# A change to a kernel

A Trainium2 kernel in Tile for eight cores. Each change is traced through the code before it is run; then its result is given, and at the end why.

## The inputs

From the reference program:

~~~python
kernel_name = 'mk_decoder_postln_d1_seqx_r4_422b66'
~~~

The reference program's inputs, by name, type and shape, before any split over the cores:

~~~text
x: bfloat16 [16, 128, 1024]
ctx_4096: bfloat16 [16, 128, 1024]
L0_attn_W_in: bfloat16 [4096, 1024]
L0_attn_conv_w: bfloat16 [2048, 4]
L0_attn_conv_b: bfloat16 [2048]
L0_attn_W_x: bfloat16 [96, 2048]
L0_attn_W_dt: bfloat16 [2048, 64]
L0_attn_b_dt: bfloat16 [2048]
L0_attn_A_log: bfloat16 [2048, 16]
L0_attn_D: bfloat16 [2048]
L0_attn_W_out: bfloat16 [1024, 2048]
L0_xattn_Wq: bfloat16 [512, 128]
L0_xattn_Wk: bfloat16 [512, 128]
L0_xattn_Wv: bfloat16 [512, 128]
L0_xattn_Wo: bfloat16 [128, 512]
L0_xattn_bo: bfloat16 [128]
L0_xattn_g: bfloat16 [1, 128, 1]
L0_ffn_router_w: bfloat16 [4, 1024]
L0_ffn_A: bfloat16 [4, 16, 1024]
L0_ffn_B: bfloat16 [4, 1024, 16]
~~~

## The kernel

This version passes the check below.

~~~python
import contextlib
import math
import concourse.bass as bass
import concourse.tile as tile
from concourse import mybir
from concourse.masks import make_identity
from concourse.kernels.custom_comms.operand import get_peer_info
from concourse.libnrt import ArmIdentity
BF = mybir.dt.bfloat16
F32 = mybir.dt.float32
ACT = mybir.ActivationFunctionType
ALU = mybir.AluOpType
AX = mybir.AxisListType
P = 128
H = 1024
DIN = 2048
KT = 16
N = 16
R = 64
NB = 2
HB = 8
def input_shard_spec():
    r = ("core_a", "core_b", "hbm")
    return {"x": (r, None, None), "ctx_4096": (r, None, None)}
def kernel(tc, ins, outs):
    nc = tc.nc
    pe, dve, act, pool, sp = nc.tensor, nc.vector, nc.scalar, nc.gpsimd, nc.sync
    with (
        tc.sbuf_pool(name="const", bufs=1) as cp,
        tc.psum_pool(name="psum", bufs=1) as pp,
    ):
        def st(shape, dt, name, tag=None, bufs=1):
            return cp.tile(shape, dt, name=name, tag=tag or name, bufs=bufs)
        def ps(tag, name, dt=F32, bufs=2):
            w = 512 if dt == F32 else 1024
            return pp.tile([P, w], dt, name=name, tag=tag, bufs=bufs)
        TAGS = {"pb": 2, "y": 1, "f": 1, "wo": 4}
        rot = {"any": [["pb", "wo", "f", "wo", "pb", "wo", "y", "wo"], 0],
               "pro": [["wo", "pb", "wo", "f", "wo", "pb", "wo"], 0],
               "fill": [["wo", "f", "wo", "wo", "wo"], 0],
               "f": [["f"], 0]}
        def rps(which, name, dt=F32):
            lst, k = rot[which]
            rot[which][1] += 1
            t = lst[k % len(lst)]
            return ps(t, name, dt, TAGS[t])
        E = mybir.EngineType
        ms = contextlib.ExitStack()
        ms.enter_context(tc.manual_schedule(engines={E.PE, E.DVE, E.Activation, E.Pool}))
        xT = st([P, HB, 256], BF, "xT")
        WkT = st([P, 1, 512], BF, "WkT")
        WqT = st([P, 1, 512], BF, "WqT")
        WoT = st([P, 4, P], BF, "WoT")
        ctxTt = st([P, NB, HB, P], BF, "ctxTt")
        ctxT = [ctxTt[:, b] for b in range(NB)]
        wxT = st([P, KT, 96], BF, "wxT")
        ctx = st([P, NB, H], BF, "ctx")
        wv = st([P, 4, P], BF, "wv")
        smallw = st([16, 6 * P], BF, "smallw")
        alog = st([16, P, N], BF, "alog", "dB")
        wdt = st([P, KT, R], BF, "wdt")
        wdtT = st([R + 1, DIN], BF, "wdtT")
        bo = st([P, 1], BF, "bo")
        gg = st([P, 1], BF, "gg")
        wbx = [st([P, HB, 1024], BF, f"wbx{i}", "win", 4) for i in range(2)]
        wbg = [st([P, HB, 1024], BF, f"wbg{i}", "win", 4) for i in range(2)]
        win = [wbx[i // 2][:, :, (i % 2) * 512:(i % 2) * 512 + 512] for i in range(4)]
        wing = [wbg[i // 2][:, :, (i % 2) * 512:(i % 2) * 512 + 512] for i in range(4)]
        x_in = ins["x"]
        W_in = ins["L0_attn_W_in"]
        tr = sp.dma_start_transpose
        act.dma_start(out=ctx[:], in_=ins["ctx_4096"][:, :, :].rearrange("b c n -> c b n"))
        act.dma_start(out=smallw[:, 0:512], in_=ins["L0_attn_conv_w"][:, :].rearrange("(k p) j -> k (p j)", p=P))
        act.dma_start(out=smallw[:, 512:640], in_=ins["L0_attn_conv_b"][:].rearrange("(k p) -> k p", p=P))
        act.dma_start(out=smallw[:, 640:768], in_=ins["L0_attn_D"][:].rearrange("(k p) -> k p", p=P))
        act.dma_start(out=alog[:], in_=ins["L0_attn_A_log"][:, :].rearrange("(k p) n -> k p n", p=P))
        act.dma_start(out=wdtT[R:R + 1, :], in_=ins["L0_attn_b_dt"][:].rearrange("(o d) -> o d", o=1))
        tr(out=WkT[:], in_=ins["L0_xattn_Wk"][:, :])
        tr(out=xT[:], in_=x_in[:, :, :].rearrange("b t h -> (b t) h"))
        for i in range(2):
            tr(out=wbx[0][:, :, i * 256:(i + 1) * 256], in_=W_in[i * 256:(i + 1) * 256, :])
        for i in range(1, 4):
            tr(out=win[i], in_=W_in[i * 512:(i + 1) * 512, :])
            if i == 1:
                tr(out=wxT[:], in_=ins["L0_attn_W_x"][:, :])
        sp.dma_start(out=wdt[:], in_=ins["L0_attn_W_dt"][:, :].rearrange("(k p) r -> p k r", p=P))
        for i in range(4):
            tr(out=wing[i], in_=W_in[DIN + i * 512:DIN + (i + 1) * 512, :])
            if i == 0:
                tr(out=WoT[:], in_=ins["L0_xattn_Wo"][:, :])
                for b in range(NB):
                    tr(out=ctxT[b], in_=ins["ctx_4096"][b, :, :])
                sp.dma_start(out=wv[:], in_=ins["L0_xattn_Wv"][:, :].rearrange("(k p) c -> p k c", p=P))
                sp.dma_start(out=bo[:], in_=ins["L0_xattn_bo"][:].rearrange("(o u) -> o u", u=1))
                sp.dma_start(out=gg[:], in_=ins["L0_xattn_g"][:, :, :].rearrange("a c u -> c (a u)"))
        tr(out=WqT[:], in_=ins["L0_xattn_Wq"][:, :])
        ident = st([P, P], BF, "ident")
        make_identity(nc, ident[:])
        ones = st([P, P], BF, "ones")
        dve.memset(ones[:], 1.0)
        c_mh = st([P, 8], F32, "c_mh")
        dve.memset(c_mh[:], -0.5)
        c_eps = st([P, 1], F32, "c_eps")
        dve.memset(c_eps[:], 1e-5)
        xpads = [st([P, 2, NB, P + 3], BF, f"xpad{i}") for i in range(3)]
        for i in range(3):
            dve.memset(xpads[i][:, :, :, 0:3], 0.0)
        onehot = st([32, 32, P], BF, "onehot", "kh")
        dve.memset(onehot[:], 0.0)
        pool.affine_select(out=onehot[:], in_=onehot[:], compare_op=ALU.not_equal, fill=1.0, base=0, pattern=[[-1, 32], [0, P]], channel_multiplier=1)
        hsel = st([P, 4, 8], BF, "hsel")
        dve.memset(hsel[:], 0.0)
        for k in range(4):
            for j in range(2):
                dve.memset(hsel[64 * j:64 * j + 64, k, 2 * k + j:2 * k + j + 1], 1.0)
        hselT = st([8, 512], BF, "hselT")
        nhselT = st([8, 512], BF, "nhselT")
        trilt = st([P, 4, 4], F32, "trilt")
        dve.memset(trilt[:], 0.0)
        for e in range(1, 4):
            dve.memset(trilt[:, e, 0:e], 1.0)
        NA = 2
        a_buf = [st([P, NB, N, P], BF, f"abuf{i}") for i in range(NA)]
        for i in range(NA):
            dve.memset(a_buf[i][:, :, :, 0:1], 0.0)
        tsT = st([R + 1, NB, P], BF, "tsT")
        dve.memset(tsT[R:R + 1, :, :], 1.0)
        mx2 = st([P, NB, 4, 2], F32, "mx2")
        kq = [(b, k, hf) for b in range(NB) for k in range(4) for hf in range(2)]
        def kmax():
            if kq:
                b, k, hf = kq.pop(0)
                pk = rps("pro", "kps")
                pe.matmul(pk[:], WkT[:, 0, k * P:(k + 1) * P], ctx[:, b, hf * 512:(hf + 1) * 512], start=True, stop=True)
                dve.tensor_reduce(mx2[:, b, k, hf:hf + 1], pk[:], AX.X, ALU.max)
        for _ in range(3):
            kmax()
        cvec = st([P, 6, KT], F32, "cvec")
        pt = rps("pro", "cvps", BF)
        for j in range(4):
            pe.transpose(pt[:, j * KT:(j + 1) * KT], smallw[:, 0:512].rearrange("k (p j) -> k j p", j=4)[:, j, :], ident[0:16, 0:16])
        for j in range(2):
            pe.transpose(pt[:, (4 + j) * KT:(5 + j) * KT], smallw[:, 512 + j * P:512 + (j + 1) * P], ident[0:16, 0:16])
        dve.tensor_copy(cvec[:].rearrange("p a b -> p (a b)"), pt[:, 0:6 * KT])
        for _ in range(4):
            kmax()
        nA = st([P, KT, N], F32, "nA")
        def neg_a():
            pt = rps("pro", "alps", BF)
            for n in range(N):
                pe.transpose(pt[:, n * KT:(n + 1) * KT], alog[:, :, n], ident[0:16, 0:16])
            act.activation(nA[:].rearrange("p k n -> p n k"), pt[:, 0:N * KT].rearrange("p (n k) -> p n k", n=N), ACT.Exp)
            act.preload_act_table_set("silu_and_others")
        u = st([P, KT, NB, P], BF, "u")
        cvd_t = st([P, 2, 2, 4, P], BF, "cvd_t", "gh")
        acc_t = st([P, 2, 2, NB, P], F32, "acc_t", "Cb")
        pssm = ps("y", "pssm", F32, 1)
        Dd = st([P, KT, P], BF, "Dd")
        convd = {}
        for s_ in range(1, 8, 2):
            convd[s_] = cvd_t[:, (s_ // 2) % 2]
        def build_convd(s_):
            for j in range(2):
                for jj in range(4):
                    pool.tensor_scalar(convd[s_][:, j, jj, :], ident[:], cvec[:, jj, 2 * s_ + j:2 * s_ + j + 1], None, ALU.mult)
        build_convd(1)
        build_convd(3)
        def ssm_mm(kt):
            for b in range(NB):
                pe.matmul(pssm[:, b * 96:(b + 1) * 96], u[:, kt, b, :], wxT[:, kt, :], start=(kt == 0 and b == 0), stop=(kt == KT - 1), skip_group_check=True)
        def in_proj(s_):
            pi = rps("pro", "inps")
            for j in range(2):
                kt = 2 * s_ + j
                for hb in range(HB):
                    pe.matmul(pi[:, j * 256:(j + 1) * 256], win[kt // 4][:, hb, (kt % 4) * P:(kt % 4 + 1) * P], xT[:, hb, :], start=(hb == 0), stop=(hb == HB - 1))
            act.activation(xpads[s_ % 3][:, :, :, 3:], pi[:].rearrange("p (k b t) -> p k b t", k=2, b=NB), ACT.Copy)
        def conv(s_):
            xpad = xpads[s_ % 3]
            if s_ % 2:
                pc = rps("pro", "cvps2")
                for j in range(2):
                    for jj in range(4):
                        pe.matmul(pc[:, j * 256:(j + 1) * 256], convd[s_][:, j, jj, :], xpad[:, j, :, jj:jj + P], start=(jj == 0), stop=(jj == 3))
                srcs = [pc[:, j * 256:(j + 1) * 256].rearrange("p (b t) -> p b t", b=NB) for j in range(2)]
                if s_ + 4 < 8:
                    build_convd(s_ + 4)
            else:
                acc = acc_t[:, (s_ // 2) % 2]
                for j in range(2):
                    kt = 2 * s_ + j
                    dve.tensor_scalar(acc[:, j], xpad[:, j, :, 0:P], cvec[:, 0, kt:kt + 1], None, ALU.mult)
                    for jj in range(1, 4):
                        dve.scalar_tensor_tensor(acc[:, j], xpad[:, j, :, jj:jj + P], cvec[:, jj, kt:kt + 1], acc[:, j], ALU.mult, ALU.add)
                srcs = [acc[:, j] for j in range(2)]
            for j in range(2):
                kt = 2 * s_ + j
                act.activation(u[:, kt, :, :], srcs[j], ACT.Silu, bias=cvec[:, 4, kt:kt + 1])
        def wdt_tr(g4):
            pt = rps("pro", "wdtps", BF)
            for j in range(8):
                pe.transpose(pt[0:R, j * P:(j + 1) * P], wdt[:, g4 * 8 + j, :], ident[:])
            dve.tensor_copy(wdtT[0:R, g4 * 1024:(g4 + 1) * 1024], pt[0:R, :])
        for s_ in range(8):
            in_proj(s_)
            if s_ == 0:
                neg_a()
            if s_ >= 1:
                conv(s_ - 1)
            kmax()
            if s_ == 2:
                kmax()
            if s_ >= 3:
                ssm_mm(2 * s_ - 6)
                ssm_mm(2 * s_ - 5)
        ssm_mm(10)
        ssm_mm(11)
        conv(7)
        act.preload_act_table_set("softplus")
        wdt_tr(0)
        ssm_mm(12)
        ssm_mm(13)
        wdt_tr(1)
        ssm_mm(14)
        ssm_mm(15)
        pool.tensor_scalar(nA[:], nA[:], -1.0, None, ALU.mult)
        for kt in range(KT):
            pool.tensor_scalar(Dd[:, kt, :], ident[:], cvec[:, 5, kt:kt + 1], None, ALU.mult)
        ssm = st([P, NB, 96], F32, "ssm")
        dve.tensor_copy(ssm[:].rearrange("p b c -> p (b c)"), pssm[:, 0:192])
        sq = st([P, NB, 96], F32, "sq")
        dve.tensor_tensor(sq[:], ssm[:], ssm[:], ALU.mult)
        ssq = st([P, 3, NB], F32, "ssq")
        rms = st([P, 3, NB], F32, "rms")
        dve.tensor_reduce(ssq[:, 0, :], sq[:, :, 0:R], AX.X, ALU.add)
        dve.tensor_scalar(ssq[:, 0, :], ssq[:, 0, :], 1.0 / R, 1e-6, ALU.mult, ALU.add)
        pool.tensor_tensor(rms[:, 0, :], ssq[:, 0, :], c_mh[:, 0:2], ALU.pow)
        dve.tensor_reduce(ssq[:, 1:3, :].rearrange("p a b -> p b a"), sq[:, :, R:96].rearrange("p b (a n) -> p b a n", a=2), AX.X, ALU.add)
        dve.tensor_scalar(ssq[:, 1:3, :], ssq[:, 1:3, :], 1.0 / N, 1e-6, ALU.mult, ALU.add)
        pool.tensor_tensor(rms[:, 1:3, :].rearrange("p a b -> p (a b)"), ssq[:, 1:3, :].rearrange("p a b -> p (a b)"), c_mh[:, 0:4], ALU.pow)
        tsn = st([P, NB, R], BF, "tsn")
        Bf = st([P, NB, N], BF, "Bf")
        Cf = st([P, NB, N], BF, "Cf")
        for b in range(NB):
            dve.tensor_scalar(tsn[:, b, :], ssm[:, b, 0:R], rms[:, 0, b:b + 1], None, ALU.mult)
        pt = rps("pro", "tsps", BF)
        for b in range(NB):
            pe.transpose(pt[0:R, b * P:(b + 1) * P], tsn[:, b, :], ident[:])
        dve.tensor_copy(tsT[0:R, :, :].rearrange("p b t -> p (b t)"), pt[0:R, 0:256])
        for b in range(NB):
            dve.tensor_scalar(Cf[:, b, :], ssm[:, b, R + N:96], rms[:, 2, b:b + 1], None, ALU.mult)
        for b in range(NB):
            dve.tensor_scalar(Bf[:, b, :], ssm[:, b, R:R + N], rms[:, 1, b:b + 1], None, ALU.mult)
        dt = st([P, KT, NB, P], BF, "dt")
        dtuT = {}
        dtu = [st([P, 2, NB, P], BF, f"dtu{k2}", "dtu", 8) for k2 in range(KT // 2)]
        Cb = st([P, NB, N, P], BF, "Cb")
        dB = st([P, NB, N, P], BF, "dB")
        CT = st([32, P], BF, "CT")
        def dt_part(k2):
            pd = rps("pro", "dtps")
            for j in range(2):
                kt = 2 * k2 + j
                pe.matmul(pd[:, j * 256:(j + 1) * 256], wdtT[:, kt * P:(kt + 1) * P], tsT[:].rearrange("p b t -> p (b t)"), start=True, stop=True)
            act.activation(dt[:, 2 * k2:2 * k2 + 2, :, :].rearrange("p k b t -> p (k b t)"), pd[:], ACT.Softplus)
        def dtu_mul(k2, eng):
            eng.tensor_tensor(dtu[k2][:], dt[:, 2 * k2:2 * k2 + 2, :, :], u[:, 2 * k2:2 * k2 + 2, :, :], ALU.mult)
        def dtu_tr(k2, eng, which="fill"):
            pt = rps(which, "dtuTps", BF)
            for b in range(NB):
                for j in range(2):
                    pe.transpose(pt[:, (b * 2 + j) * P:(b * 2 + j + 1) * P], dtu[k2][:, j, b, :], ident[:])
            dtuT[k2] = st([P, NB, 256], BF, f"dtuT{k2}", "dtuT", 3)
            o, i = dtuT[k2][:], pt[:, 0:512].rearrange("p (b d) -> p b d", b=2)
            if eng is act:
                act.activation(o, i, ACT.Copy)
            else:
                eng.tensor_copy(o, i)
        def build_dB(b, q):
            qs = slice(4 * q, 4 * q + 4)
            dve.tensor_tensor(dB[:, b, qs, :], ident[:].unsqueeze(1).to_broadcast([P, 4, P]), Bf[:, b, qs].unsqueeze(2).to_broadcast([P, 4, P]), ALU.mult)
        def build_Cb(b, q, eng):
            pc = rps("fill", "cbps")
            for n in range(4):
                pe.matmul(pc[:, n * P:(n + 1) * P], onehot[:, b * N + 4 * q + n, :], CT[:], start=True, stop=True)
            o = Cb[:, b, 4 * q:4 * q + 4, :].rearrange("p n t -> p (n t)")
            if eng is act:
                act.activation(o, pc[:], ACT.Copy)
            else:
                eng.tensor_copy(o, pc[:])
        def do_a(kt, n):
            act.activation(a_buf[kt % NA][:, :, n, 1:P], dt[:, kt, :, 1:P], ACT.Exp, scale=nA[:, kt, n:n + 1])
        dt_part(0)
        pt = rps("pro", "CTps", BF)
        pe.transpose(pt[0:32, 0:P], Cf[:].rearrange("p b n -> p (b n)"), ident[:])
        dve.tensor_copy(CT[:], pt[0:32, 0:P])
        dtu_mul(0, dve)
        build_dB(0, 0)
        for k2 in range(1, 8):
            dt_part(k2)
            if k2 == 3:
                dtu_tr(0, dve, "pro")
                build_dB(0, 1)
                build_dB(1, 0)
            if k2 < 7:
                dtu_mul(k2, pool)
        act.preload_act_table_set("exp_and_others")
        for n in range(4):
            do_a(0, n)
        build_Cb(0, 0, dve)
        build_dB(1, 1)
        for n in range(4, 8):
            do_a(0, n)
        build_Cb(0, 1, dve)
        early = {
            0: [lambda: build_Cb(1, 0, act), lambda: build_Cb(1, 1, act)],
            1: [lambda: build_dB(0, 2), lambda: build_Cb(0, 2, act)],
            2: [lambda: build_dB(0, 3), lambda: build_Cb(0, 3, dve)],
            3: [lambda: build_dB(1, 2), lambda: build_Cb(1, 2, act)],
            4: [lambda: build_dB(1, 3), lambda: build_Cb(1, 3, act)],
            5: [lambda: dtu_mul(7, dve)],
        }
        gth = {}
        gh = st([P, KT, NB, P], BF, "gh")
        MT = [st([P, 4, P], BF, f"MT{b}") for b in range(NB)]
        W2 = st([P, 8, P], BF, "W2")
        rAT = st([P, HB, 68], BF, "rAT")
        BTt = st([P, H], BF, "BT", "wxT")
        BT = BTt[0:R, :]
        gsc = st([P, 1], F32, "gsc")
        bog = st([P, 1], F32, "bog")
        bof = st([P, 1], F32, "bof")
        rA = st([P, H], BF, "rA", "wdt")
        Bn = st([P, HB, 4, 16], BF, "Bn")
        sp.dma_start(out=rA[0:64, :], in_=ins["L0_ffn_A"][:, :, :].rearrange("e r d -> (e r) d"))
        sp.dma_start(out=rA[64:68, :], in_=ins["L0_ffn_router_w"][:, :])
        for e in range(4):
            sp.dma_start(out=Bn[:, :, e, :], in_=ins["L0_ffn_B"][e, :, :].rearrange("(k p) r -> p k r", p=P))
        woutT = [st([P, KT, 512], BF, f"woutT{i}", "win", 4) for i in range(2)]
        for i in range(2):
            tr(out=woutT[i][:], in_=ins["L0_attn_W_out"][i * 512:(i + 1) * 512, :])
        def gate(k2):
            box = []
            def part(z):
                j, hh = z // 2, z % 2
                if z == 0:
                    box.append(rps("fill", "gtps"))
                pi = box[0]
                kt = 2 * k2 + j
                for hb in range(hh * 4, hh * 4 + 4):
                    pe.matmul(pi[:, j * 256:(j + 1) * 256], wing[kt // 4][:, hb, (kt % 4) * P:(kt % 4 + 1) * P], xT[:, hb, :], start=(hb == 0), stop=(hb == HB - 1))
                if z == 3:
                    act.activation(gh[:, 2 * k2:2 * k2 + 2, :, :].rearrange("p k b t -> p (k b t)"), pi[:], ACT.Copy, scale=0.5)
            return [lambda z=z: part(z) for z in range(4)]
        def gtanh(k2):
            gth[k2] = st([P, 512], BF, f"gth{k2}", "gth", 2)
            act.activation(gth[k2][:], gh[:, 2 * k2:2 * k2 + 2, :, :].rearrange("p k b t -> p (k b t)"), ACT.Tanh)
        def f_w2(o2_):
            pw = rps("fill", "w2ps")
            for k in range(4):
                pe.matmul(pw[:, k * P:(k + 1) * P], wv[o2_ * 64:o2_ * 64 + 64, k, :], WoT[o2_ * 64:o2_ * 64 + 64, k, :], start=True, stop=True)
            act.activation(W2[:].rearrange("p (k o) c -> p o k c", o=2)[:, o2_], pw[:].rearrange("p (k c) -> p k c", k=4), ACT.Copy)
        def f_misc():
            dve.tensor_scalar(gsc[:], gg[:], math.sqrt(128.0), None, ALU.mult)
            dve.tensor_tensor(bog[:], bo[:], gsc[:], ALU.mult)
            dve.tensor_copy(bof[:], bo[:])
            pt = rps("fill", "hselps", BF)
            for k in range(4):
                pe.transpose(pt[0:8, k * P:(k + 1) * P], hsel[:, k, :], ident[:])
            act.activation(hselT[:], pt[0:8, 0:512], ACT.Copy)
            act.activation(nhselT[:], pt[0:8, 0:512], ACT.Copy, scale=-1.0)
        def f_rA():
            pt = rps("f", "rAps", BF)
            for hb in range(HB):
                pe.transpose(pt[:, hb * 68:(hb + 1) * 68], rA[0:68, hb * P:(hb + 1) * P], ident[0:68, 0:68])
            act.activation(rAT[:].rearrange("p a b -> p (a b)"), pt[:, 0:HB * 68], ACT.Copy)
        def f_BT():
            pt = rps("f", "BTps", BF)
            for hb in range(HB):
                pe.transpose(pt[0:R, hb * P:(hb + 1) * P], Bn[:, hb, :, :].rearrange("p e r -> p (e r)"), ident[:])
            act.activation(BT, pt[0:R, :], ACT.Copy, scale=4.0)
        def ctx_items(b, wh):
            mxb = st([P, 4], BF, f"mxb{b}")
            nmx = st([1, 512], BF, f"nmx{b}", "nmx", 1)
            kh = st([P, HB, 512], BF, f"kh{b}", "kh")
            G = st([P, 512], BF, f"G{b}", "smallw", 1)
            rks = st([P, 4], F32, f"rks{b}")
            def f0():
                dve.tensor_tensor(mxb[:], mx2[:, b, :, 0], mx2[:, b, :, 1], ALU.max)
                pt = rps(wh, "mxps", BF)
                for k in range(4):
                    pe.transpose(pt[0:1, k * P:(k + 1) * P], mxb[:, k:k + 1], ident[:])
                act.activation(nmx[:], pt[0:1, 0:512], ACT.Copy, scale=-1.0)
            def f1(t8):
                pk = rps(wh, "khps")
                pe.matmul(pk[:], ctx[:, b, t8 * P:(t8 + 1) * P], WkT[:, 0, :], start=True, stop=False)
                pe.matmul(pk[:], ones[0:1, :], nmx[:], start=False, stop=True)
                act.activation(kh[:, t8, :], pk[:], ACT.Exp)
            box = []
            def f2(hh):
                if hh == 0:
                    box.append(rps(wh, "gps"))
                for t8 in range(hh * 4, hh * 4 + 4):
                    pe.matmul(box[0][:], ctxT[b][:, t8, :], kh[:, t8, :], start=(t8 == 0), stop=(t8 == 7))
                if hh == 1:
                    act.activation(G[:], box[0][:], ACT.Copy)
            def f3():
                pks = rps(wh, "ksps")
                for k in range(4):
                    for t8 in range(8):
                        pe.matmul(pks[:, k:k + 1], kh[:, t8, k * P:(k + 1) * P], ones[:, 0:1], start=(t8 == 0), stop=(t8 == 7))
                dve.reciprocal(rks[:], pks[:, 0:4])
                dve.tensor_scalar(rks[:], rks[:], 64 ** -0.5, None, ALU.mult)
            def f4():
                pm = rps(wh, "mps")
                for h in range(8):
                    k, o = h // 2, (h % 2) * 64
                    pe.matmul(pm[o:o + 64, k * P:(k + 1) * P], G[:, h * 64:(h + 1) * 64], W2[:, h, :], start=True, stop=True)
                for k in range(4):
                    act.activation(MT[b][:, k, :], pm[:, k * P:(k + 1) * P], ACT.Copy, scale=rks[:, k:k + 1])
            return [f0] + [(lambda t8=t8: f1(t8)) for t8 in range(8)] + [lambda: f2(0), lambda: f2(1), f3, f4]
        WO0 = 66
        ev = []
        for k2 in range(1, 8):
            ev.append((16 * k2 - 9, lambda k2=k2: dtu_tr(k2, act, "fill" if k2 < 5 else "f")))
        for k2 in range(8):
            for z, f in enumerate(gate(k2)):
                ev.append((5 + 7 * k2 + 1.75 * z, f))
            ev.append((16 * k2 + 11.5, lambda k2=k2: gtanh(k2)))
        for i_, f in enumerate([lambda: f_w2(0), lambda: f_w2(1), f_misc] + ctx_items(0, "fill")):
            ev.append((11 + 3 * i_, f))
        for i_, f in enumerate(ctx_items(1, "f") + [f_rA, f_BT]):
            ev.append((WO0 + 4 + 3.4 * i_ - (1.7 if i_ == 10 else 0), f))
        ev.sort(key=lambda z: z[0])
        yg = gh
        NU = KT * 8
        LAG = 5
        def unit(i):
            kt, w = i // 8, i % 8
            p, z = w // 2, w % 2
            hf, b = (p // 2, p % 2) if kt < KT - 1 else (p % 2, p // 2)
            return kt, hf, b, 2 * hf + z
        pbt, hct, wo = {}, {}, []
        ybank = ps("y", "ybank", F32, 1)
        xtok = st([P, NB, H], BF, "xtok", "wdtT")
        def do_b(i):
            kt, hf, b, q = unit(i)
            pbt[i] = ps("pb", "pbps", F32, 2)
            pe.matmul(pbt[i][:], dtuT[kt // 2][:, b, (kt % 2) * P:(kt % 2 + 1) * P], dB[:, b, 4 * q:4 * q + 4, :], start=True, stop=True)
        hbox = []
        def do_scan(i):
            kt, hf, b, q = unit(i)
            if i % 2 == 0:
                hbox.append(st([P, 1024], BF, "h", "h", 3))
            h = hbox[-1]
            z = i % 2
            dve.tensor_tensor_scan(h[:, z * 512:(z + 1) * 512], a_buf[kt % NA][:, b, 4 * q:4 * q + 4, :].rearrange("p n t -> p (n t)"), pbt.pop(i)[:], 0.0, ALU.mult, ALU.add)
            if z == 1:
                hc = st([P, 1024], BF, "hc", "hc", 4)
                if i >= NU - 4:
                    for zz in range(2):
                        dve.tensor_tensor(hc[:, zz * 512:(zz + 1) * 512], h[:, zz * 512:(zz + 1) * 512], Cb[:, b, 8 * hf + 4 * zz:8 * hf + 4 * zz + 4, :].rearrange("p n t -> p (n t)"), ALU.mult)
                else:
                    pool.tensor_tensor(hc[:], h[:], Cb[:, b, 8 * hf:8 * hf + 8, :].rearrange("p n t -> p (n t)"), ALU.mult)
                hct[i - 1] = hc[:, 0:512]
                hct[i] = hc[:, 512:1024]
        def ycols(kt, b):
            return (kt % 2) * 256 + b * P
        def do_nsum(i):
            kt, hf, b, q = unit(i)
            if i % 8 == 0:
                c = ycols(kt, 0)
                pe.matmul(ybank[:, c:c + 256], Dd[:, kt, :], u[:, kt, :, :], start=True, stop=False, skip_group_check=True)
            hc = hct.pop(i)
            c = ycols(kt, b)
            for n in range(4):
                pe.matmul(ybank[:, c:c + P], ident[:], hc[:, n * P:(n + 1) * P], start=False, stop=(q == 3 and n == 3), skip_group_check=True)
        def do_gate(kt, b0, nb, eng):
            t2 = st([P, 256], BF, "t2", "t2", 2)
            c = ycols(kt, b0)
            g0 = (kt % 2) * 256 + b0 * P
            dve.scalar_tensor_tensor(t2[:, 0:nb * P], gth[kt // 2][:, g0:g0 + nb * P], 1.0, ybank[:, c:c + nb * P], ALU.add, ALU.mult)
            eng.tensor_tensor(yg[:, kt, b0:b0 + nb, :].rearrange("p b t -> p (b t)"), t2[:, 0:nb * P], gh[:, kt, b0:b0 + nb, :].rearrange("p b t -> p (b t)"), ALU.mult)
        def wo_start():
            for b in range(NB):
                for hf in range(2):
                    t = ps("wo", f"wops{b}{hf}", F32, 4)
                    pe.matmul(t[:], ident[:], xtok[:, b, hf * 512:(hf + 1) * 512], start=True, stop=False)
                    wo.append(t)
        def wo_mm(kt, z):
            b, hf = z // 2, z % 2
            pe.matmul(wo[z][:], yg[:, kt, b, :], woutT[hf][:, kt, :], start=False, stop=(kt == KT - 1))
        wk = 0
        do_b(0)
        for i in range(NU):
            kt, w = i // 8, i % 8
            if i + 1 < NU:
                do_b(i + 1)
            do_scan(i)
            for f in early.pop(i, []):
                f()
            if kt == 0 and w < 2:
                for n in range(8 + 4 * w, 12 + 4 * w):
                    do_a(0, n)
            if kt + 1 < KT:
                do_a(kt + 1, 2 * w)
                do_a(kt + 1, 2 * w + 1)
            if 0 <= i - LAG < NU - 6:
                do_nsum(i - LAG)
            while ev and i >= ev[0][0]:
                ev.pop(0)[1]()
            if i == WO0 - 2:
                sp.dma_start(out=xtok[:], in_=x_in[:, :, :].rearrange("b t h -> t b h"))
            if w == LAG and kt >= 1:
                do_gate(kt - 1, 0, NB, pool)
            if i == WO0:
                wo_start()
            elif i > WO0:
                for _ in range(2 if i > NU - 8 else 1):
                    if wk // 4 <= (i - LAG - 2) // 8 - 1 and wk < 4 * (KT - 1):
                        wo_mm(wk // 4, wk % 4)
                        wk += 1
            if i == NU - 2:
                do_nsum(NU - 6)
                do_nsum(NU - 5)
        while ev:
            ev.pop(0)[1]()
        act.preload_act_table_set("natural_log_exp_and_others")
        L_ = KT - 1
        do_gate(L_, 0, 1, dve)
        while wk < 4 * (KT - 1):
            wo_mm(wk // 4, wk % 4)
            wk += 1
        wo_mm(L_, 0)
        wo_mm(L_, 1)
        for i in range(NU - 4, NU):
            do_nsum(i)
        def last_gate():
            do_gate(L_, 1, 1, dve)
            wo_mm(L_, 2)
            wo_mm(L_, 3)
        HF = [slice(0, 512), slice(512, 1024)]
        x12 = st([P, 4, H], BF, "x12", "dB")
        x1 = [x12[:, b, :] for b in range(NB)]
        x2 = [x12[:, 2 + b, :] for b in range(NB)]
        eT = [st([P, 4, H], BF, "eT0", "Cb"), st([P, 4, H], BF, "eT1", "u")]
        t8k = st([P, 4, H], BF, "t8k", "dt")
        o2t = st([P, 4, 2, 512], BF, "o2t", "kh")
        rnt = st([P, 4, 512], F32, "rnt", "abuf0")
        rrt = st([P, NB, H], F32, "rrt", "abuf1")
        def ln_stats(st6, src, hf):
            dve.bn_stats(st6[:, hf, :], src)
        def ln_scale(st6, b, tag):
            mv = st([P, 2], F32, f"mv{tag}{b}")
            dve.bn_aggr(mv[:], st6[:].rearrange("p a b -> p (a b)"))
            lv = st([P, 3], F32, f"lv{tag}{b}")
            act.activation(lv[:, 0:1], mv[:, 1:2], ACT.Ln, bias=c_eps[:, 0:1])
            act.activation(lv[:, 1:2], lv[:, 0:1], ACT.Exp, scale=-0.5)
            dve.tensor_scalar(lv[:, 2:3], mv[:, 0:1], lv[:, 1:2], -1.0, ALU.mult, ALU.mult)
            return mv, lv
        def ln_apply(lv, out_ap, src, eng, mv):
            if eng is act:
                act.activation(out_ap, src, ACT.Identity, bias=lv[:, 2:3], scale=lv[:, 1:2])
            else:
                dve.tensor_scalar(out_ap, src, mv[:, 0:1], lv[:, 1:2], ALU.subtract, ALU.mult)
        r2 = set()
        st6b = [st([P, 2, 6], F32, f"st6b{b}") for b in range(NB)]
        def ln1(b):
            st6 = st([P, 2, 6], F32, f"st6a{b}")
            for hf in range(2):
                ln_stats(st6, wo[b * 2 + hf][:], hf)
            mv, lv = ln_scale(st6, b, "a")
            yield
            for hf in range(2):
                ln_apply(lv, x1[b][:, HF[hf]], wo[b * 2 + hf][:], act if hf == 0 else dve, mv)
            yield
        def item(b, t8):
            pq = rps("any", "qps")
            nmax = st([P, 8], BF, f"nmax{b}{t8}", "nmax", 4)
            pe.matmul(pq[:], x1[b][:, t8 * P:(t8 + 1) * P], WqT[:, 0, :], start=True, stop=True, skip_group_check=True)
            dve.tensor_reduce(nmax[:], pq[:].rearrange("p (h d) -> p h d", h=8), AX.X, ALU.max)
            yield
            pt = rps("any", "mxT", BF)
            m = st([8, P], BF, f"m{b}{t8}", "m8", 4)
            pe.transpose(pt[0:8, 0:P], nmax[:], ident[:])
            act.activation(m[:], pt[0:8, 0:P], ACT.Copy)
            yield
            ee = st([P, 2, 512], BF, f"ee{b}{t8}", "h", 3)
            pe.matmul(pq[:], m[:], nhselT[:], start=False, stop=True, skip_group_check=True)
            act.activation(ee[:, 0, :], pq[:], ACT.Exp)
            yield
            rs = st([P, 2, 8], F32, f"rs{b}{t8}", "rs", 4)
            e3 = ee[:, 0, :].rearrange("p (h d) -> p h d", h=8)
            dve.tensor_reduce(rs[:, 0, :], e3, AX.X, ALU.add)
            dve.reciprocal(rs[:, 1, :], rs[:, 0, :])
            pool.tensor_tensor(ee[:, 1, :].rearrange("p (h d) -> p h d", h=8), e3, rs[:, 1, :].unsqueeze(2).to_broadcast([P, 8, 64]), ALU.mult)
            yield
            yield
            pt = rps("any", "eTps", BF)
            for k in range(4):
                pe.transpose(pt[:, k * P:(k + 1) * P], ee[:, 1, k * P:(k + 1) * P], ident[:])
            o, i_ = eT[b][:, :, t8 * P:(t8 + 1) * P], pt[:, 0:512].rearrange("p (k n) -> p k n", k=4)
            if t8 % 2 == 0:
                act.activation(o, i_, ACT.Copy)
            else:
                dve.tensor_copy(o, i_)
            yield
        def half(b, hf):
            sl = HF[hf]
            o2, sq2 = o2t[:, b * 2 + hf, 0, :], o2t[:, b * 2 + hf, 1, :]
            rn = rnt[:, b * 2 + hf, :]
            po = rps("any", "o2ps")
            for k in range(4):
                pe.matmul(po[:], MT[b][:, k, :], eT[b][:, k, sl], start=(k == 0), stop=(k == 3))
            act.activation(sq2, po[:], ACT.Square, bias=bof[:])
            act.activation(o2, po[:], ACT.Identity, bias=bog[:], scale=gsc[:])
            yield
            pn = rps("any", "nps")
            pe.matmul(pn[:], ones[:], sq2, start=True, stop=True)
            act.activation(rn, pn[:], ACT.Ln)
            act.activation(rn, rn, ACT.Exp, scale=-0.5)
            yield
            dve.scalar_tensor_tensor(o2, rn, 1e12, o2, ALU.min, ALU.mult)
            pool.tensor_tensor(rrt[:, b, sl], o2, x1[b][:, sl], ALU.add)
            yield
            ln_stats(st6b[b], rrt[:, b, sl], hf)
            r2.add((b, hf))
            yield
        def post(b):
            mv, lv = ln_scale(st6b[b], b, "b")
            yield
            for hf in range(2):
                ln_apply(lv, x2[b][:, HF[hf]], rrt[:, b, HF[hf]], act if hf == 0 else dve, mv)
            pt = rps("any", "x2T", BF)
            for hb in range(HB):
                pe.transpose(pt[:, hb * P:(hb + 1) * P], x2[b][:, hb * P:(hb + 1) * P], ident[:])
            x2T = t8k[:, b, :].rearrange("p (a c) -> p a c", a=HB)
            act.activation(t8k[:, b, 0:512], pt[:, 0:512], ACT.Copy)
            dve.tensor_copy(t8k[:, b, 512:1024], pt[:, 512:1024])
            yield
            pl = rps("any", "lmps")
            for hb in range(HB):
                pe.matmul(pl[:, 0:68], x2T[:, hb, :], rAT[:, hb, :], start=(hb == 0), stop=(hb == HB - 1))
            lm = st([P, 68], F32, f"lm{b}")
            dve.tensor_copy(lm[:], pl[:, 0:68])
            lg = lm[:, 64:68]
            nm = st([P, 4], F32, f"nm{b}")
            dve.tensor_reduce(nm[:, 0:1], lg, AX.X, ALU.max, negate=True)
            ex = st([P, 4], F32, f"ex{b}")
            act.activation(ex[:], lg, ACT.Exp, bias=nm[:, 0:1])
            l_j = lg.unsqueeze(1).to_broadcast([P, 4, 4])
            l_e = lg.unsqueeze(2).to_broadcast([P, 4, 4])
            gt = st([P, 4, 4], F32, f"gt{b}")
            eq = st([P, 4, 4], F32, f"eq{b}")
            dve.tensor_tensor(eq[:], l_j, l_e, ALU.is_equal)
            dve.tensor_tensor(gt[:], l_j, l_e, ALU.is_gt)
            dve.tensor_tensor(eq[:], eq[:], trilt[:], ALU.mult)
            dve.tensor_tensor(gt[:], gt[:], eq[:], ALU.add)
            rk = st([P, 4], F32, f"rk{b}")
            dve.tensor_reduce(rk[:], gt[:], AX.X, ALU.add)
            gv = st([P, 4], F32, f"gv{b}")
            dve.scalar_tensor_tensor(gv[:], rk[:], 1.5, ex[:], ALU.is_lt, ALU.mult)
            yield
            dve.tensor_reduce(nm[:, 1:2], gv[:], AX.X, ALU.add)
            dve.reciprocal(nm[:, 2:3], nm[:, 1:2])
            gm = st([P, 4, 16], BF, f"gm{b}")
            dve.scalar_tensor_tensor(gm[:], lm[:, 0:64].rearrange("p (e r) -> p e r", e=4), nm[:, 2:3], gv[:].unsqueeze(2).to_broadcast([P, 4, 16]), ALU.mult, ALU.mult)
            yield
            pt = rps("any", "gmT", BF)
            pe.transpose(pt[0:R, 0:P], gm[:].rearrange("p e r -> p (e r)"), ident[:])
            gmT = st([R, P], BF, f"gmT{b}")
            dve.tensor_copy(gmT[:], pt[0:R, 0:P])
            yield
            st6 = st([P, 2, 6], F32, f"st6c{b}")
            r3 = []
            for hf in range(2):
                pd = rps("any", "dlps")
                pe.matmul(pd[:], ident[:], x2[b][:, HF[hf]], start=True, stop=False)
                pe.matmul(pd[:], gmT[:], BT[:, HF[hf]], start=False, stop=True)
                ln_stats(st6, pd[:], hf)
                r3.append(pd)
            yield
            mv, lv = ln_scale(st6, b, "c")
            mine = t8k[:, 2 + b, :]
            for hf in range(2):
                ln_apply(lv, mine[:, HF[hf]], r3[hf][:], act if hf == 0 else dve, mv)
            yield
        def run(gens):
            return [g for g in gens if next(g, 1) is None]
        ms.close()
        l0, l1 = ln1(0), ln1(1)
        run([l0])
        last_gate()
        run([l0])
        live = []
        tick = 0
        queue = [(b, t8) for b in range(NB) for t8 in range(8)]
        nfin = {}
        posted = set()
        while queue or live or len(posted) < NB:
            live = run(live)
            if queue:
                b, t8 = queue.pop(0)
                g = item(b, t8)
                next(g)
                def fin(g=g, b=b, hf=t8 // 4):
                    yield from g
                    nfin[b, hf] = nfin.get((b, hf), 0) + 1
                live.append(fin())
            if tick < 2:
                run([l1])
            for b in range(NB):
                for hf in range(2):
                    if nfin.get((b, hf)) == 4:
                        nfin[b, hf] = 0
                        live.insert(0, half(b, hf))
                if b not in posted and (b, 0) in r2 and (b, 1) in r2:
                    posted.add(b)
                    live.insert(0, post(b))
            tick += 1
        arms = [ArmIdentity(k, n=128) for k in range(128)]
        at = {a.logical: a.pa for a in arms}
        mine = [t8k[:, 2 + b, :] for b in range(NB)]
        every = [st([P, 8, H], BF, f"every{b}", "win", 4) for b in range(NB)]
        o = outs[0][:, :, :].rearrange("(r b) t f -> b t r f", b=NB)
        with tc.collective(replica_groups=[list(range(8))], shared_outs=[e[:] for e in every], sems=NB) as cc:
            for b in range(NB):
                for arm in tc.SwitchCoreId([E.Pool, E.SP], n=128):
                    base, r = arm.logical - arm.logical % 8, arm.logical % 8
                    if r:
                        to = get_peer_info(arm.pa, at[base])
                        cc.remote_dma(every[b][:, r, :], mine[b], remote_sem=cc.sems[b], pid=to.peer_pid, routing_id=to.peer_routing_id, dma_engine_mask=to.peer_dma_mask)
                    else:
                        if b == 0:
                            cc.wait_entry_barrier(synchronizes=[e[:] for e in every])
                        inc = sum(bin(get_peer_info(at[base + k], at[base]).peer_dma_mask).count("1") for k in range(1, 8))
                        sp.dma_start(out=o[b][:, 0, :], in_=mine[b])
                        cc.wait_inc(cc.sems[b], inc, acquire=[every[b][:]])
                        sp.dma_start(out=o[b][:, 1:8, :], in_=every[b][:, 1:8, :])
~~~

## The check

Each version is built for the chip and then run in the instruction-level simulator with its race detector on. The run must end, and the outputs must be finite and agree with the reference within bounds. A version can fail by a data race, a semaphore race, a deadlock, NaN or inf, wrong values, a read of memory that it has not written, or a refusal by the build. The simulator fills memory that was never written with NaN and refuses most reads of bytes that still belong to an earlier tile. Tile gives a tile its slot at its first write; tiles of one tag take their slots in the order in which the code first writes them, while other ready work may be reordered; a deadlock over slots is found when the kernel is built. The race detector takes semaphore waits and drains, with what follows from them, as order. Queue order serves between TensorE's matmuls and transposes, except in the row-tile case below; on another engine it does not order a compute instruction's write after an earlier compute instruction's read, whatever the distance. It also counts as data races, when nothing orders them, two engines on one PSUM bank and 32-partition quadrant, reads included; two matmuls from different row tiles of one tiling mode into one bank and quadrant; and two Pool instructions in which different Q7 cores both read or both write the same 16 partitions, the cores being counted from each operand's start partition. A wait on an engine's compute instruction covers its earlier compute instructions. Most reads of SBUF or PSUM bytes last written under another tensor's name are refused, padding included.

## Change 1, to the kernel above

~~~diff
--- before.py
+++ after.py
@@ -39,6 +39,7 @@
                "pro": [["wo", "pb", "wo", "f", "wo", "pb", "wo"], 0],
                "fill": [["wo", "f", "wo", "wo", "wo"], 0],
                "f": [["f"], 0]}
+        later = []
         def rps(which, name, dt=F32):
             lst, k = rot[which]
             rot[which][1] += 1
@@ -114,7 +115,11 @@
             for j in range(2):
                 dve.memset(hsel[64 * j:64 * j + 64, k, 2 * k + j:2 * k + j + 1], 1.0)
         hselT = st([8, 512], BF, "hselT")
-        nhselT = st([8, 512], BF, "nhselT")
+        nhselT = st([P, 512], BF, "nhselT")
+        pool.memset(nhselT[:], 0.0)
+        m_buf = [st([P, P], BF, f"mbuf{i}") for i in range(4)]
+        for i in range(4):
+            pool.memset(m_buf[i][:], 0.0)
         trilt = st([P, 4, 4], F32, "trilt")
         dve.memset(trilt[:], 0.0)
         for e in range(1, 4):
@@ -368,7 +373,7 @@
             for k in range(4):
                 pe.transpose(pt[0:8, k * P:(k + 1) * P], hsel[:, k, :], ident[:])
             act.activation(hselT[:], pt[0:8, 0:512], ACT.Copy)
-            act.activation(nhselT[:], pt[0:8, 0:512], ACT.Copy, scale=-1.0)
+            act.activation(nhselT[0:8, :], pt[0:8, 0:512], ACT.Copy, scale=-1.0)
         def f_rA():
             pt = rps("f", "rAps", BF)
             for hb in range(HB):
@@ -409,9 +414,13 @@
                 for k in range(4):
                     for t8 in range(8):
                         pe.matmul(pks[:, k:k + 1], kh[:, t8, k * P:(k + 1) * P], ones[:, 0:1], start=(t8 == 0), stop=(t8 == 7))
-                dve.reciprocal(rks[:], pks[:, 0:4])
-                dve.tensor_scalar(rks[:], rks[:], 64 ** -0.5, None, ALU.mult)
+                def fin():
+                    dve.reciprocal(rks[:], pks[:, 0:4])
+                    dve.tensor_scalar(rks[:], rks[:], 64 ** -0.5, None, ALU.mult)
+                later.append(fin)
             def f4():
+                while later:
+                    later.pop(0)()
                 pm = rps(wh, "mps")
                 for h in range(8):
                     k, o = h // 2, (h % 2) * 64
@@ -421,16 +430,17 @@
             return [f0] + [(lambda t8=t8: f1(t8)) for t8 in range(8)] + [lambda: f2(0), lambda: f2(1), f3, f4]
         WO0 = 66
         ev = []
+        tanh_at = {}
         for k2 in range(1, 8):
             ev.append((16 * k2 - 9, lambda k2=k2: dtu_tr(k2, act, "fill" if k2 < 5 else "f")))
         for k2 in range(8):
             for z, f in enumerate(gate(k2)):
-                ev.append((5 + 7 * k2 + 1.75 * z, f))
-            ev.append((16 * k2 + 11.5, lambda k2=k2: gtanh(k2)))
+                ev.append((3 + 7 * k2 + 1.75 * z, f))
+            tanh_at[16 * k2 + 12] = k2
         for i_, f in enumerate([lambda: f_w2(0), lambda: f_w2(1), f_misc] + ctx_items(0, "fill")):
             ev.append((11 + 3 * i_, f))
         for i_, f in enumerate(ctx_items(1, "f") + [f_rA, f_BT]):
-            ev.append((WO0 + 4 + 3.4 * i_ - (1.7 if i_ == 10 else 0), f))
+            ev.append((WO0 + 4 + 3 * i_, f))
         ev.sort(key=lambda z: z[0])
         yg = gh
         NU = KT * 8
@@ -490,7 +500,7 @@
         def wo_mm(kt, z):
             b, hf = z // 2, z % 2
             pe.matmul(wo[z][:], yg[:, kt, b, :], woutT[hf][:, kt, :], start=False, stop=(kt == KT - 1))
-        wk = 0
+        wk = last_ev = 0
         do_b(0)
         for i in range(NU):
             kt, w = i // 8, i % 8
@@ -507,8 +517,13 @@
                 do_a(kt + 1, 2 * w + 1)
             if 0 <= i - LAG < NU - 6:
                 do_nsum(i - LAG)
-            while ev and i >= ev[0][0]:
+            if i in tanh_at:
+                gtanh(tanh_at[i])
+            while later and i >= last_ev + 2:
+                later.pop(0)()
+            if ev and i >= ev[0][0] and (i < WO0 or i >= last_ev + 2):
                 ev.pop(0)[1]()
+                last_ev = i
             if i == WO0 - 2:
                 sp.dma_start(out=xtok[:], in_=x_in[:, :, :].rearrange("b t h -> t b h"))
             if w == LAG and kt >= 1:
@@ -523,11 +538,10 @@
             if i == NU - 2:
                 do_nsum(NU - 6)
                 do_nsum(NU - 5)
-        while ev:
-            ev.pop(0)[1]()
+                do_gate(KT - 1, 0, 1, dve)
+        assert not ev and not later, (len(ev), len(later))
         act.preload_act_table_set("natural_log_exp_and_others")
         L_ = KT - 1
-        do_gate(L_, 0, 1, dve)
         while wk < 4 * (KT - 1):
             wo_mm(wk // 4, wk % 4)
             wk += 1
@@ -581,9 +595,9 @@
             dve.tensor_reduce(nmax[:], pq[:].rearrange("p (h d) -> p h d", h=8), AX.X, ALU.max)
             yield
             pt = rps("any", "mxT", BF)
-            m = st([8, P], BF, f"m{b}{t8}", "m8", 4)
+            m = m_buf[t8 % 4]
             pe.transpose(pt[0:8, 0:P], nmax[:], ident[:])
-            act.activation(m[:], pt[0:8, 0:P], ACT.Copy)
+            act.activation(m[0:8, :], pt[0:8, 0:P], ACT.Copy)
             yield
             ee = st([P, 2, 512], BF, f"ee{b}{t8}", "h", 3)
             pe.matmul(pq[:], m[:], nhselT[:], start=False, stop=True, skip_group_check=True)
~~~

### Trace

1. The hunks in order.
 - `later = []` is a new Python list.
 - `nhselT` grows from `[8, 512]` to `[P, 512]` and gets a Pool memset. Four `m_buf` tiles of `[P, P]` BF are added, each with a Pool memset.
 - `f_misc` writes `nhselT[0:8, :]`.
 - `f3` defers its two DVE instructions on `pks` into `later`, and `f4` drains that list.
 - Gate events start at 3 instead of 5, `gtanh` moves to the dict `tanh_at`, and the second ctx list is spaced by 3.
 - `last_ev` is introduced. At most one event runs per trip, and from 66 on events are at least two trips apart.
 - `do_gate(KT - 1, 0, 1, dve)` moves into trip NU-2, and an assert replaces the drain loop.
 - `m` becomes `m_buf[t8 % 4]`, and its copy writes rows 0 to 7.

2. Space and legality of the new tiles. `nhselT` takes 1024 B per partition either way, because the allocator reserves the bytes on all partitions. The four `m_buf` tiles of 256 B replace tag "m8", four slots of 256 B. Growth is about zero. Pool memsets touch SBUF only and start at partition 0.

3. The wide matmul: `pe.matmul(pq[:], m[:], nhselT[:], start=False, ...)` now contracts over 128 rows. Who writes rows 8 to 127? `pool.memset(m_buf[i][:], 0.0)` and `pool.memset(nhselT[:], 0.0)`, under the same names, and later writes touch only rows 0:8. The extra terms are 0 times 0. The ACT write of `nhselT[0:8, :]` after the Pool memset is a write-after-write on one tile, which dependency tracking orders. Output stays `[128, 512]` in the same bank as the first matmul, now also with 128 rows. No missing bytes.

4. Reuse of `m_buf`. Item number q is started at tick q, writes m at q+1 and issues the matmul at q+2. The next user of the same buffer, q+4, writes at q+5. For b=1, q=8 gives t8=0, the same buffer as q=4, so the distance is still 4. The code therefore puts every old read ahead of the new write, and the tile history orders the write after that read across ACT and PE. Closed.

5. Does the event list drain before the assert? Events before trip 66 are four `dtu_tr` (7, 23, 39, 55), 32 gate parts (3 to 57.25) and 16 ctx/w2/misc items (11 to 56): 52 in all. One per trip from 3 needs up to about 54. Dense suffixes: 27 events from 31 end near 57; 21 from 38 end near 58; 13 from 45 end near 57. All are done by about 60, before `wo_start` at 66.

6. The later events, run by hand with spacing 2: f0 at 70, `dtu_tr(5)` at 72, then f1 at 74, 76, 79, 82, 85, `dtu_tr(6)` at 87, f1 at 89, 91, 94, f2 at 97 and 100, `dtu_tr(7)` at 103, f3 at 105. At 107 `while later and i >= last_ev + 2` runs the deferred pair, and f4 follows in that trip. `f_rA` is at 109 and `f_BT` at 112. Both lists are empty by 127, so the assert holds.

7. Deadlines. `dtuT[k2]` is first read by `do_b` in trip 16*k2-1. For k2=7 that is 111, against 103; for k2=1 it is 15, against 8 (trip 7 takes the gate part due at 6.5). `gtanh(0)` at 12 needs all of gate 0, whose last part (8.25) runs at 9. `gtanh(7)` is at 124, and `do_gate(14)` at 125. Each gate is written before its tanh. With two gth slots, `gth[k2-2]` has its last read at 16*k2-11, before 16*k2+12.

8. Could deferring the `pks` read cause a slot deadlock? Tag "f" has one slot, so an f tile first written between f3 and its deferred read would block PE while DVE may sit behind a scan that needs PE. For b=1 the f users around it are `dtu_tr(7)` at 103 and f4. The sort is stable and `dtu_tr` was appended first, so it precedes f3; f4 drains `later` before its own `rps`. No f tile falls in between. For b=0, f3 is due at 53 and f4 at 56, with only `dtu_tr(4)` at 55 allocating between them. The "fill" list comes back to "f" after five allocations and fills four "wo" slots only after at least four. Closed.

9. The same question for tiles held across events. Gate 0 spans 3 to 9 with Cb(1,3) and `dtu_tr(1)` allocated inside: 2. Gate 5 (38 to 43.25) has ctx 38, dtu 39, ctx 41: 3. Gate 7 (52 to 57.25) has f3, `dtu_tr(4)`, f4: 3. None reaches a slot held by itself. For b=1, the f2 bank is held from 97 to 100, and no `dtu_tr` lies between; the removed -1.7 shift is not needed with these times.

10. Other tags. `kh0` first writes after trip 23, while onehot's last use is `build_Cb` in trip 4. `gh` is first written by gate 0, after the convolutions that used `cvd_t` are issued. `nmx1` and `G1` come after every b=0 event. `wing` DMAs are issued long before trip 3, so an earlier gate only waits. Closed.

11. The moved `do_gate(15, 0, 1, dve)`. At trip 126 the loop runs `do_nsum(121)`, then 122 and 123. For kt=15, `p // 2` makes units 120 to 123 b=0, so columns 256:384 are complete. `gth[7]` exists from 124. Could it close a cycle? DVE waits for nsum 123, whose hc is a Pool product of scan 123, already issued; `do_b(127)` precedes it on PE. No cycle. The later nsum 124 to 127 write the same bank, and Tile's bank tracking orders them after the DVE read; the `has_written` bits stay, since the Trainium skill's PSUM page says VectorE does not change them and no start follows. `wo_mm(15, 0)` still comes after.

12. Accumulation inside a gate bank: part z=2 issues a start on columns 256:512 after columns 0:256 have finished. By the Trainium skill's PSUM page only bits are cleared, not data, so the first half survives.

13. Weighing: no fault was found. The riskiest new access is the full-height read of `m[:]`, closed by `pool.memset(m_buf[i][:], 0.0)`; next is the deferred `pks` read, closed by f4 draining `later` first. The forecast is that the version passes.

Verdict before the run: it passes the check (chance of passing: 90 in 100).

### Result

The version passed the check.

## Why change 1 passed

A near version read memory that it had not written, or went out of bounds:

~~~text
concourse.bass_interp.WorkerFailure: Worker process crashed during simulation: 1 (exit code 1), 2 (exit code 1), 3 (exit code 1), 4 (exit code 1), 5 (exit code 1), 6 (exit code 1), 7 (exit code 1), 8 (exit code 1)
Worker 1 raised RuntimeError: Attempt to read data for sbuf tensor gh_724 (id: 70) accessed memory that's potentially conflicting with
- cvd_t_233 (line 33, id: 47)
(The other workers' errors are in this exception's `raised`, and on stderr.)
~~~

From that version to this one:

~~~diff
--- before.py
+++ after.py
@@ -420,4 +420,6 @@
                 later.append(fin)
             def f4():
+                while later:
+                    later.pop(0)()
                 pm = rps(wh, "mps")
                 for h in range(8):
@@ -434,6 +436,6 @@
         for k2 in range(8):
             for z, f in enumerate(gate(k2)):
-                ev.append((5 + 7 * k2 + 1.75 * z, f))
-            tanh_at[16 * k2 + 11] = k2
+                ev.append((3 + 7 * k2 + 1.75 * z, f))
+            tanh_at[16 * k2 + 12] = k2
         for i_, f in enumerate([lambda: f_w2(0), lambda: f_w2(1), f_misc] + ctx_items(0, "fill")):
             ev.append((11 + 3 * i_, f))
~~~

The weak point is the order between gate 0 and `gtanh(0)`, since the tanh now runs at a fixed trip from `tanh_at` while gate parts run at most one event per trip. In each trip `if i in tanh_at:` stands before the `if ev and ...` block.

Here the parts fall due at 3, 4.75, 6.5 and 8.25. They run in trips 3, 5, 7 and 9, with `dtu_tr(1)`, due at 7, in trip 8. Part 3 issues the ACT copy into `gh` in trip 9, and `tanh_at[16 * k2 + 12] = k2` reads it in trip 12.

In the near version the parts were due at 5, 6.75, 8.5 and 10.25, so the last ran in trip 11. `tanh_at[16 * k2 + 11]` put `gtanh(0)` in trip 11 too, ahead of that event. The tanh therefore read `gh` before any write. `gh` shares tag "gh" with `cvd_t`, which still held the bytes; the message names exactly these two tensors.

The rule comes from the check and the message: most reads of bytes that still belong to an earlier tile are refused, this one among them. By this recount either shift alone would restore the order for gate 0 (not run).

On a chip. No chip run of this version is shown, and a pass in the simulator leaves that open.

The trace in hindsight. The forecast was right. Step 7 decided it: last part of gate 0 in trip 9, `gtanh(0)` in trip 12, "Each gate is written before its tanh". Recounted, this holds. Steps 5 and 6 also recount: 52 early events, then 70, 72, 74 up to 109 and 112, and the assert held in the run. Step 13 names the full-height read of `m[:]` as riskiest; the near run points to the margin of step 7 instead. The result settles the doubts on slots in steps 8 and 9 and the moved `do_gate` of step 11 for the check.

To carry over. When work moves from one sorted event queue to fixed trips beside a throttled queue, compute the trip in which the last producer event really runs, and check which of the two comes first within a shared trip.
